# Deeper software pipeline for the three attention layers and the relation layer: one more slot of lookahead, later normalisation, reordered work per engine

A Trainium2 kernel in raw Bass, reviewed for correctness before it was run.

## The reference

~~~python
import numpy as np
import jax
import jax.numpy as jnp
def _softmax(x, axis=-1):
    return jax.nn.softmax(x, axis=axis)
def _gelu(x):
    return jax.nn.gelu(x, approximate=True)
def _silu(x):
    return jax.nn.silu(x)
def _sigmoid(x):
    return jax.nn.sigmoid(x)
def _layernorm(x, axis=-1, eps=1e-05):
    m = jnp.mean(x, axis=axis, keepdims=True)
    v = jnp.var(x, axis=axis, keepdims=True)
    return (x - m) / jnp.sqrt(v + eps)
def _scatter_add(tgt, idx, src, axis=0):
    return tgt.at[idx].add(src)
def _segment_sum(src, seg, n):
    return jax.ops.segment_sum(src, seg, n)
kernel_name = 'mk_adj_resnorm_d4_adj_r2_89043f'
def setup_inputs(seed: int=0):
    np.random.seed(seed)
    _w = jnp.asarray
    def _rec_inputs():
        import jax
        import jax.numpy as jnp
        _gk = jax.random.key(seed)
        x = -0.0002928 + 1 * jax.random.normal(jax.random.fold_in(_gk, 1), (16, 512, 128), jnp.float32)
        _w = (1.0 + jnp.arange(512, dtype=jnp.float32)) ** (-0.5)
        _w = _w / _w.mean()
        _pij = jnp.clip(0.03125 * _w[:, None] * _w[None, :], 0.0, 1.0)
        _a = jax.random.uniform(jax.random.fold_in(_gk, 2), (16, 512, 512)) < _pij
        adj = _a.astype(jnp.int32)
        return (x, adj)
    x, adj = _rec_inputs()
    def _L0_gnn_setup():
        import jax, jax.numpy as jnp
        import numpy as np
        NEG_INF = -1000000000.0
        LEAKY_SLOPE = 0.2
        key = jax.random.key(seed)
        k1, k2, k3, k4 = jax.random.split(key, 4)
        B, N, D_in, D_out = (8, 1024, 128, 128)
        x = jax.random.normal(k1, (B, N, D_in), dtype=jnp.float32)
        adj_matrix = jax.random.randint(k2, (B, N, N), 0, 2, dtype=jnp.int32)
        W = jax.random.normal(k3, (D_out, D_in), dtype=jnp.float32) / np.sqrt(D_in)
        a = jax.random.normal(k4, (1, 2 * D_out), dtype=jnp.float32) / np.sqrt(2 * D_out)
        return {'x': x, 'adj_matrix': adj_matrix, 'W': W, 'a': a}
    _L0_gnn_all = _L0_gnn_setup()
    _L0_gnn_in = {k: v for k, v in _L0_gnn_all.items() if k in ('W', 'a')}
    del _L0_gnn_all
    def _L1_gnn_setup():
        import jax, jax.numpy as jnp
        import numpy as np
        B, N, F_IN, F_OUT = (8, 1024, 128, 128)
        ALPHA = 0.2
        NEG_BIG = -9000000000000000.0
        key = jax.random.key(seed)
        k1, k2, k3, k4 = jax.random.split(key, 4)
        x = jax.random.normal(k1, (B, N, F_IN), dtype=jnp.float32)
        adj = jax.random.randint(k2, (B, N, N), 0, 2, dtype=jnp.int32)
        gain = 1.414
        lim_W = gain * np.sqrt(6.0 / (F_IN + F_OUT))
        W = jax.random.uniform(k3, (F_IN, F_OUT), dtype=jnp.float32, minval=-lim_W, maxval=lim_W)
        lim_a = gain * np.sqrt(6.0 / (2 * F_OUT + 1))
        a = jax.random.uniform(k4, (2 * F_OUT, 1), dtype=jnp.float32, minval=-lim_a, maxval=lim_a)
        return {'x': x, 'adj': adj, 'W': W, 'a': a}
    _L1_gnn_all = _L1_gnn_setup()
    _L1_gnn_in = {k: v for k, v in _L1_gnn_all.items() if k in ('W', 'a')}
    del _L1_gnn_all
    def _L2_gnn_setup():
        import jax, jax.numpy as jnp
        import numpy as np
        B, N, IN_F, OUT_F = (8, 1024, 128, 128)
        ALPHA = 0.2
        NEG_INF = -1000000000.0
        key = jax.random.key(seed)
        ks = jax.random.split(key, 8)
        h = jax.random.normal(ks[0], (B, N, IN_F), dtype=jnp.float32)
        adj = jax.random.randint(ks[1], (B, N, N), 0, 2, dtype=jnp.int32)
        W_w = jax.random.normal(ks[2], (OUT_F, IN_F), dtype=jnp.float32) * (1.414 / np.sqrt(IN_F + OUT_F))
        W_b = jnp.zeros((OUT_F,), dtype=jnp.float32)
        ai_w = jax.random.normal(ks[3], (1, OUT_F), dtype=jnp.float32) * (1.414 / np.sqrt(OUT_F + 1))
        ai_b = jnp.zeros((1,), dtype=jnp.float32)
        aj_w = jax.random.normal(ks[4], (1, OUT_F), dtype=jnp.float32) * (1.414 / np.sqrt(OUT_F + 1))
        aj_b = jnp.zeros((1,), dtype=jnp.float32)
        return {'h': h, 'adj': adj, 'W_w': W_w, 'W_b': W_b, 'ai_w': ai_w, 'ai_b': ai_b, 'aj_w': aj_w, 'aj_b': aj_b}
    _L2_gnn_all = _L2_gnn_setup()
    _L2_gnn_in = {k: v for k, v in _L2_gnn_all.items() if k in ('W_w', 'W_b', 'ai_w', 'ai_b', 'aj_w', 'aj_b')}
    del _L2_gnn_all
    def _L3_gnn_setup():
        import jax, jax.numpy as jnp
        import numpy as np
        B, N, D_IN, D_OUT, R = (8, 1024, 128, 128, 4)
        key = jax.random.key(seed)
        k1, k2, k3, k4 = jax.random.split(key, 4)
        x = jax.random.normal(k1, (B, N, D_IN), dtype=jnp.float32)
        adj = jnp.zeros((1,), dtype=jnp.float32)
        relation = jax.random.randint(k2, (B, N, N), 0, R + 1, dtype=jnp.int32)
        weight = jax.random.normal(k3, (R, D_IN, D_OUT), dtype=jnp.float32) * 0.05
        bias = jax.random.normal(k4, (D_OUT,), dtype=jnp.float32) * 0.05
        return {'x': x, 'adj': adj, 'relation': relation, 'weight': weight, 'bias': bias}
    _L3_gnn_all = _L3_gnn_setup()
    _L3_gnn_in = {k: v for k, v in _L3_gnn_all.items() if k in ('adj', 'weight', 'bias')}
    del _L3_gnn_all
    return {'x': x, 'adj': adj, 'L0_gnn_W': _L0_gnn_in['W'], 'L0_gnn_a': _L0_gnn_in['a'], 'L1_gnn_W': _L1_gnn_in['W'], 'L1_gnn_a': _L1_gnn_in['a'], 'L2_gnn_W_w': _L2_gnn_in['W_w'], 'L2_gnn_W_b': _L2_gnn_in['W_b'], 'L2_gnn_ai_w': _L2_gnn_in['ai_w'], 'L2_gnn_ai_b': _L2_gnn_in['ai_b'], 'L2_gnn_aj_w': _L2_gnn_in['aj_w'], 'L2_gnn_aj_b': _L2_gnn_in['aj_b'], 'L3_gnn_adj': _L3_gnn_in['adj'], 'L3_gnn_weight': _L3_gnn_in['weight'], 'L3_gnn_bias': _L3_gnn_in['bias']}
def reference(x, adj, L0_gnn_W, L0_gnn_a, L1_gnn_W, L1_gnn_a, L2_gnn_W_w, L2_gnn_W_b, L2_gnn_ai_w, L2_gnn_ai_b, L2_gnn_aj_w, L2_gnn_aj_b, L3_gnn_adj, L3_gnn_weight, L3_gnn_bias):
    import jax
    import jax.numpy as jnp
    def _L0_gnn_ref(x, adj_matrix, W, a):
        import jax, jax.numpy as jnp
        import numpy as np
        NEG_INF = -1000000000.0
        LEAKY_SLOPE = 0.2
        h = jnp.einsum('bnd,od->bno', x, W)
        D = h.shape[-1]
        a_left, a_right = (a[0, :D], a[0, D:])
        e = (h @ a_left)[:, :, None] + (h @ a_right)[:, None, :]
        e = jnp.where(e > 0, e, LEAKY_SLOPE * e)
        e = jnp.where(adj_matrix == 0, NEG_INF, e)
        alpha = jax.nn.softmax(e, axis=-1)
        return jnp.einsum('bij,bjd->bid', alpha, h)
    def _L1_gnn_ref(x, adj, W, a):
        import jax, jax.numpy as jnp
        import numpy as np
        B, N, F_IN, F_OUT = (8, 1024, 128, 128)
        ALPHA = 0.2
        NEG_BIG = -9000000000000000.0
        h = jnp.einsum('bnf,fo->bno', x, W)
        a1 = a[:F_OUT, 0]
        a2 = a[F_OUT:, 0]
        s1 = h @ a1
        s2 = h @ a2
        e = jax.nn.leaky_relu(s1[:, :, None] + s2[:, None, :], negative_slope=ALPHA)
        att = jnp.where(adj > 0, e, jnp.float32(NEG_BIG))
        att = jax.nn.softmax(att, axis=1)
        h_prime = jnp.einsum('bij,bjo->bio', att, h)
        return jax.nn.elu(h_prime)
    def _L2_gnn_ref(h, adj, W_w, W_b, ai_w, ai_b, aj_w, aj_b):
        import jax, jax.numpy as jnp
        import numpy as np
        B, N, IN_F, OUT_F = (8, 1024, 128, 128)
        ALPHA = 0.2
        NEG_INF = -1000000000.0
        Wh = jnp.einsum('bni,oi->bno', h, W_w) + W_b
        Wh1 = jnp.einsum('bnf,of->bno', Wh, ai_w) + ai_b
        Wh2 = jnp.einsum('bnf,of->bno', Wh, aj_w) + aj_b
        e = Wh1 + jnp.swapaxes(Wh2, 1, 2)
        e = jnp.where(e >= 0, e, ALPHA * e)
        attention = jnp.where(adj > 0, e, NEG_INF)
        attention = jax.nn.softmax(attention, axis=2)
        h_hat = jnp.einsum('bnm,bmf->bnf', attention, Wh)
        return jax.nn.elu(h_hat)
    def _L3_gnn_ref(x, adj, relation, weight, bias):
        import jax, jax.numpy as jnp
        import numpy as np
        B, N, D_IN, D_OUT, R = (8, 1024, 128, 128, 4)
        rel_ids = jnp.arange(1, weight.shape[0] + 1, dtype=relation.dtype)
        masks = (relation[None] == rel_ids[:, None, None, None]).astype(x.dtype)
        h = jnp.einsum('rbnm,bmd->rbnd', masks, x)
        y = jnp.einsum('rbnd,rdo->bno', h, weight)
        return y + bias
    x = _layernorm(x + _L0_gnn_ref(x, adj, L0_gnn_W, L0_gnn_a), axis=-1)
    x = _layernorm(x + _L1_gnn_ref(x, adj, L1_gnn_W, L1_gnn_a), axis=-1)
    x = _layernorm(x + _L2_gnn_ref(x, adj, L2_gnn_W_w, L2_gnn_W_b, L2_gnn_ai_w, L2_gnn_ai_b, L2_gnn_aj_w, L2_gnn_aj_b), axis=-1)
    x = _layernorm(x + _L3_gnn_ref(x, L3_gnn_adj, adj, L3_gnn_weight, L3_gnn_bias), axis=-1)
    return x
_drawn_inputs = setup_inputs
def setup_inputs(seed=0):
    import zlib
    import numpy as np
    out = dict(_drawn_inputs(seed))
    spreads = {'L2_gnn_W_b': (0.0, 0.1)}
    factors = {'L3_gnn_bias': 4.1}
    for name, (base, spread) in spreads.items():
        noise = np.random.default_rng([zlib.crc32(name.encode()), seed]).standard_normal(out[name].shape)
        drawn = base * np.exp(spread * noise) if base else spread * noise
        out[name] = jnp.asarray(drawn.astype(out[name].dtype))
    for name, factor in factors.items():
        out[name] = (out[name] * factor).astype(out[name].dtype)
    return out
~~~

## The kernel before

This version passed the check below.

Parts that the change does not touch are left out, as marked.

~~~python
from contextlib import ExitStack
import concourse.bass as bass
from concourse import mybir
F32 = mybir.dt.float32
BF16 = mybir.dt.bfloat16
I32 = mybir.dt.int32
ALU = mybir.AluOpType
ACT = mybir.ActivationFunctionType
AX = mybir.AxisListType
P = 128
G = 16
N = 512
D = 128
C = N // P
REL = 4
EPS = 1e-5
SLOPE = 0.2
R_MAX = 5.5e34
TINY = 1e-37
LAYERS = 3
UNROLL = 4
S1, S2, DEG = 129, 130, 131
LOOP_END = 13
TILT, FULL, BIAS, Z, RZ = 3, 4, 5, 6, 7
class Item:
    def __init__(self, l, g, r):
        self.l, self.g, self.r, self.b = l, g, r % 4, r % 2
        self.done = g + (G * l + 1)
        self.of_layer = g + 1
def item(n):
    return Item(n // G, n % G, n % G) if n >= 0 else None
def build(nc, x, adj, adj_rows, w0, w0t, a0, w1, w1t, a1, w2, w2t, a2, b2, ab2, w3, b3, out):
    ctx = ExitStack()
    with ctx:
        def sb(name, shape, dt=F32):
            return ctx.enter_context(nc.sbuf_tensor(name, shape, dt))
        def pb(name, shape, dt=F32):
            return ctx.enter_context(nc.psum_tensor(name, shape, dt))
        sems = {}
        def sem(name):
            if name not in sems:
                sems[name] = ctx.enter_context(nc.semaphore(name))
            return sems[name]
        X = sb("X", [P, G, C, D])
        MT = sb("MT", [P, G, C, N], BF16)
# ... lines 46 to 50 left out
        x_cur = sb("x_cur", [P, 2, C, D])
        xT = sb("xT", [P, 2, N])
        x_sum = sb("x_sum", [P, 2])
        hx = sb("hx", [P, 4, C, 132])
# ... lines 55 to 61 left out
        neg_d = sb("neg_d", [P, 2, C])
        q_rows = sb("q_rows", [P, 2, N])
        edge = sb("edge", [P, C, N])
        PT = sb("PT", [P, 2, C, N])
# ... lines 66 to 76 left out
        neg_mean = sb("neg_mean", [P, 2, C])
        offset = sb("offset", [P, 2, C])
        elu_low_arg = sb("elu_low_arg", [P, C, D])
        split = sb("split", [P, 4, 3, C, D], BF16)
        rest = sb("rest", [P, C, D])
        ident = sb("ident", [P, P])
        ones_bf = sb("ones_bf", [P, 1], BF16)
# ... lines 84 to 97 left out
        ab2_sb = sb("ab2_sb", [P, 2])
        shift_k = sb("shift_k", [P, 3])
        b2_a = sb("b2_a", [P, 2])
        b2_ab = sb("b2_ab", [P, 2])
        shift_add = sb("shift_add", [P, LAYERS, 3])
        flag_int = sb("flag_int", [P, 1], I32)
        xT_ps = pb("xT_ps", [P, N])
        h_ps = pb("h_ps", [P, C, 256])
        rows_ps = pb("rows_ps", [P, N])
        o_ps = [pb(f"o_ps{b}", [P, C, 256]) for b in range(2)]
        h_mean_ps = h_ps[:, 2:4, 132:196]
        smax_ps = h_ps[:, 0:2, 132:196]
        block = ctx.enter_context(nc.Block())
        def pipeline(eng, slot, first, layers):
            last = first + G * layers
            n = first - 3
            while n <= last:
                start = 5 if n < G else 1
                if n >= first and n % G == start:
                    l = n // G
                    with eng.Fori(start, LOOP_END - UNROLL + 1, UNROLL) as i:
                        for u in range(UNROLL):
                            slot(lambda k, u=u: Item(l, i + (u + k), start + u + k + 4), None)
                    n += LOOP_END - start
                else:
                    slot(lambda k, n=n: item(n + k) if first <= n + k < last else None, n)
                    n += 1
        def halves(it):
            return it.of_layer + (G if it.l == 2 else 0)
        def landed(it):
            return 16 * (it.g // 4 + 1) if isinstance(it.g, int) else it.g * 4 + (16 - 4 * it.r)
        def settle(eng):
            eng.wait_ge(sem("ready"), 1)
        def not_binary(eng):
            eng.wait_ge(sem("flag"), 1)
            return eng.value_load(flag_int[0:1, 0:1], min_val=0, max_val=1) > 0
        @block.sync
        def _(sp):
            for l, (w, wb, a) in enumerate(((w0t, w0, a0), (w1, w1t, a1), (w2t, w2, a2))):
# ... lines 137 to 142 left out
            def load(it):
                settle(sp)
                if not isinstance(it.g, int) or it.g >= 2:
                    sp.wait_ge(sem("mask"), it.of_layer - 2)
                    sp.wait_ge(sem("flag_sum"), it.of_layer - 2)
                sp.dma_start(adj_in[:, it.b, :, :], adj[it.g, :, :, :]).then_inc(sem(f"adj_in{it.r}"), 16)
            for n in range(4):
                sp.dma_start(X[:, 4 * n:4 * n + 4, :, :], x[4 * n:4 * n + 4, :, :, :].rearrange("g p c d -> p g c d"))\
                    .then_inc(sem(f"x_in{n}"), 16)
            def copy_x(it):
                if it.l == 0:
                    for quarter in range(4) if not isinstance(it.g, int) else (0,):
                        sp.wait_ge(sem(f"x_in{quarter}"), 16)
                settle(sp)
                if not isinstance(it.g, int) or it.l > 0 or it.g >= 2:
                    sp.wait_ge(sem("xT_ps"), it.done - 2)
                sp.dma_start(x_cur[:, it.b, :, :], X[:, it.g, :, :]).then_inc(sem(f"x_cur{it.r}"), 16)
            def copy_layer(l):
                with sp.Fori(0, G - UNROLL + 1, UNROLL) as i:
                    for u in range(UNROLL):
                        copy_x(Item(l, i + u, u))
# ... lines 164 to 197 left out
        W_IN = 16 * 12
        @block.gpsimd
        def _(pool):
# ... lines 201 to 208 left out
            def mean_and_residual(it):
# ... lines 210 to 213 left out
                if it.l in (0, 2):
                    pool.wait_ge(sem("h_mean"), halves(it))
                    if it.l == 0:
                        pool.wait_ge(sem("empty_row"), it.of_layer)
                    pool.tensor_tensor(mean_term[:, it.b, :, :],
                                       h_mean[:, it.b, :].unsqueeze(1).broadcast_to([P, C, D]),
# ... lines 220 to 233 left out
            def scale_h(it):
                pool.wait_ge(sem("rz_col"), it.of_layer)
                pool.wait_ge(sem("att"), it.done - 2)
                pool.tensor_tensor(h_scaled[:, it.b, :, :], hx[:, it.r, :, 1:1 + D],
# ... lines 238 to 276 left out
            with pool.If(not_binary(pool)):
                with pool.Fori(0, G) as g:
                    pool.wait_ge(sem("x_new"), g + (G * 2 + 1))
                    pool.wait_ge(sem("rel_x_new"), g + 1)
                    pool.tensor_copy(x_cur[:, 0, :, :], X[:, g, :, :]).then_inc(sem("rel_x_cur"), 1)
# ... lines 282 to 288 left out
        def _(pe):
# ... lines 290 to 297 left out
            def transpose_x(x_sem, done, b):
# ... lines 299 to 301 left out
                return last
            def next_transpose(it):
                if not isinstance(it.g, int) or it.l > 0 or it.g >= 1:
                    pe.wait_ge(sem("xT"), it.done - 1)
                transpose_x(sem(f"x_cur{it.r}"), landed(it) + 4 * G * it.l, it.b).then_inc(sem("xT_ps"), 1)
            def project(it):
                pe.wait_ge(sem("xT"), it.done)
                if it.l < LAYERS:
                    if not isinstance(it.g, int) or it.l > 0 or it.g >= 1:
                        pe.wait_ge(sem("hx"), it.done - 1)
                        pe.wait_ge(sem("smax"), it.done - 1)
                elif not isinstance(it.g, int) or it.g >= 1:
                    pe.wait_ge(sem("split_rest"), it.of_layer - 1)
                if it.l == 0:
                    pe.wait_ge(sem("mask"), it.of_layer)
                for c in range(C):
                    lhsT = xT[:, it.b, c * P:(c + 1) * P]
# ... lines 319 to 331 left out
                last.then_inc(sem("h_ps"), 1)
            def spread_max(it):
                pe.wait_ge(sem("smax_own"), it.done)
                pe.transpose(smax_ps, smax_own[:, it.b:it.b + 1].broadcast_to([P, P]), ident[:])\
                    .then_inc(sem("smax_ps"), 1)
            def spread_rows(it):
                if it.l == 1:
                    pe.wait_ge(sem("hx"), it.done)
                else:
                    pe.wait_ge(sem("factors"), halves(it))
                if not isinstance(it.g, int) or it.l > 0 or it.g >= 1:
                    pe.wait_ge(sem("edge"), (it.done - 1) * C)
                for c in range(C):
                    col = hx[:, it.r, c, S1:S1 + 1] if it.l == 1 else factors[:, it.b, 0, c:c + 1]
                    last = pe.transpose(rows_ps[:, c * P:(c + 1) * P], col.broadcast_to([P, P]), ident[:])
                last.then_inc(sem("rows_ps"), 1)
            def attend(it, ics):
                if ics[0] == 0:
                    pe.wait_ge(sem("PT"), it.done * C)
                    if it.l == 1:
                        pe.wait_ge(sem("h_scaled"), it.of_layer)
                for ic in ics:
                    for jc in range(C):
                        lhsT = PT[:, it.b, jc, ic * P:(ic + 1) * P]
                        if it.l == 1:
                            last = pe.matmul(o_ps[it.b][:, ic, 1:1 + D], lhsT, h_scaled[:, it.b, jc, :],
                                             start=(jc == 0), stop=(jc == C - 1))
                        else:
                            last = pe.matmul(o_ps[it.b][:, ic, 0:1 + D], lhsT, hx[:, it.r, jc, 0:1 + D],
                                             start=(jc == 0), stop=(jc == C - 1))
                if ics[-1] == C - 1:
                    last.then_inc(sem("att"), 1)
            def attention_slot(at, n):
                if at(1):
                    spread_rows(at(1))
                if at(2):
                    project(at(2))
                if n == G - 2:
                    pe.wait_ge(sem("flag_own"), 1)
                    pe.wait_ge(sem("xT"), at(2).done)
                    pe.transpose(xT_ps[:, 0:P], flag_own[:, 0:1].broadcast_to([P, P]), ident[:])\
                        .then_inc(sem("flag_ps"), 1)
                    pe.wait_ge(sem("flag_max"), 1)
                if at(3):
                    next_transpose(at(3))
                if at(0):
                    attend(at(0), (0, 1))
                if at(2):
                    spread_max(at(2))
                if at(0):
                    attend(at(0), (2, 3))
            def relate(o, g, r, first, final):
                for ic in range(C):
                    for jc in range(C):
                        for part in range(3):
                            last = pe.matmul(o[:, ic, 1:1 + D], MT[:, g, jc, ic * P:(ic + 1) * P],
                                             split[:, r, part, jc, :], start=(first and jc == 0 and part == 0),
                                             stop=(final and jc == C - 1 and part == 2),
                                             skip_group_check=not (first and final))
                return last
            def relation_slot(at, n):
                if at(2):
                    project(at(2))
                if at(3):
                    next_transpose(at(3))
                if at(0):
                    it = at(0)
                    pe.wait_ge(sem("split"), it.of_layer)
                    pe.wait_ge(sem("y_sum"), it.done - 2)
                    relate(o_ps[it.b], it.g, it.r, True, True).then_inc(sem("att"), 1)
            pipeline(pe, attention_slot, 0, LAYERS)
            pe.wait_ge(sem("w_late"), 32)
            pe.wait_ge(sem("y_sum"), G * LAYERS)
            with pe.If(not_binary(pe)):
                with pe.Fori(0, G) as g:
                    transpose_x(sem("rel_x_cur"), g + 1, 0).then_inc(sem("rel_xT_ps"), 1)
                    pe.wait_ge(sem("rel_xT"), g + 1)
                    for r in range(REL):
                        pe.wait_ge(sem("rel_split_rest"), g * REL + (r + 1))
                        for c in range(C):
                            last = pe.matmul(h_ps[:, c, 0:D], xT[:, 0, c * P:(c + 1) * P], w_rel[:, r, :],
                                             start=True, stop=True)
                        last.then_inc(sem("rel_h_ps"), 1)
                        pe.wait_ge(sem("rel_split"), g * REL + (r + 1))
                        pe.wait_ge(sem("rel_mask"), g * REL + (r + 1))
                        relate(o_ps[0], g, 0, True, True).then_inc(sem("rel_att"), 1)
            with pe.Else():
                pipeline(pe, relation_slot, G * LAYERS, 1)
        @block.scalar
        def _(act):
            act.wait_ge(sem("wa_ps"), 1)
            for l in range(LAYERS):
                act.copy(wx[:, l, D:D + 2], xT_ps[:, 2 * l:2 * l + 2])
            act.copy(b2_a[:, :], xT_ps[:, 6:8]).then_inc(sem("wa"), 1)
            act.wait_ge(sem("ones"), 1)
            def take_xT(it):
                act.wait_ge(sem("xT_ps"), it.done)
                if not isinstance(it.g, int) or it.l > 0 or it.g >= 2:
                    act.wait_ge(sem("h_ps"), it.done - 2)
                extra = dict(accum_out=x_sum[:, it.b:it.b + 1]) if it.l in (0, 2) else {}
                act.activation(xT[:, it.b, :], xT_ps[:], ACT.Copy, **extra).then_inc(sem("xT"), 1)
            def take_h(it):
                act.wait_ge(sem("h_ps"), it.done)
                if it.l == LAYERS:
                    act.copy(split[:, it.r, 0, :, :], h_ps[:, :, 0:D]).then_inc(sem("split_hi"), 1)
                    return
                if it.l in (0, 2):
                    if not isinstance(it.g, int) or it.l > 0 or it.g >= 2:
                        act.wait_ge(sem("mean_raw"), halves(it) - 2)
                    act.activation(h_mean[:, it.b, :].rearrange("p (e d) -> p e d", e=2), h_mean_ps, ACT.Copy,
                                   scale=1.0 / N).then_inc(sem("h_mean"), 1)
                width = 131 if it.l == 0 else 130
                act.copy(hx[:, it.r, :, 1:1 + width], h_ps[:, :, 0:width]).then_inc(sem("hx"), 1)
            def node_factors(it):
                act.wait_ge(sem("shifts"), halves(it))
                for f, (s, scale) in enumerate(((S1, 1 - SLOPE), (S2, 1.0), (S2, SLOPE))):
                    last = act.activation(factors_raw[:, it.b, f, :], hx[:, it.r, :, s], ACT.Exp,
                                          scale=scale, bias=shifts[:, it.b, f:f + 1])
                last.then_inc(sem("factors_raw"), 1)
            def edges(it, cs):
                if cs[0] == 0:
                    act.wait_ge(sem("rows_ps"), it.done)
                    if it.l == 1:
                        if not isinstance(it.g, int) or it.g >= 1:
                            act.wait_ge(sem("edge_lin"), (it.of_layer - 1) * C)
                        act.copy(q_rows[:, 0, :], rows_ps[:])
                        act.activation(q_rows[:, 1, :], rows_ps[:], ACT.Copy, scale=SLOPE)\
                            .then_inc(sem("rows_taken"), 1)
                        act.wait_ge(sem("col_bias"), it.of_layer)
                    else:
                        act.wait_ge(sem("neg_d"), halves(it))
                for c in cs:
                    if it.l == 1:
                        act.wait_ge(sem("edge_lin"), (it.of_layer - 1) * C + (c + 1))
                        act.activation(edge[:, c, :], edge[:, c, :], ACT.Exp, bias=col_tmp[:, it.b, BIAS, c:c + 1],
                                       scale=col_tmp[:, it.b, FULL, c:c + 1]).then_inc(sem("edge"), 1)
                    else:
                        if not isinstance(it.g, int) or it.l > 0 or it.g >= 1:
                            act.wait_ge(sem("PT"), (it.done - 2) * C + (c + 1))
                        act.activation(edge[:, c, :], rows_ps[:], ACT.Relu, bias=neg_d[:, it.b, c:c + 1],
                                       scale=factors[:, it.b, 1, c:c + 1]).then_inc(sem("edge"), 1)
            def elu(it):
                if it.l == 1:
                    act.wait_ge(sem("att"), it.done)
                    src = o_ps[it.b][:, :, 1:1 + D]
                else:
                    act.wait_ge(sem("y_lin"), it.of_layer)
                    src = y[:, it.b, :, :]
                act.activation(elu_low_arg[:, :, :], src, ACT.Relu, scale=-1.0).then_inc(sem("elu_low_arg"), 1)
                act.wait_ge(sem("elu_low_arg"), it.done - G)
                act.wait_ge(sem("y_sum"), it.done - 1)
                act.activation(elu_exp[:, :, :], elu_low_arg[:, :, :], ACT.Exp, scale=-1.0)\
                    .then_inc(sem("elu_exp"), 1)
            def normalize(b, g, offset_sem, done, name):
                act.wait_ge(offset_sem, done)
                for c in range(C):
                    last = act.activation(X[:, g, c, :], y[:, b, c, :], ACT.Identity, bias=offset[:, b, c:c + 1],
                                          scale=rstd[:, b, c:c + 1])
                last.then_inc(sem(name), 1)
            def flag(it):
                act.wait_ge(sem(f"adj_in{it.r}"), landed(it))
                if not isinstance(it.g, int) or it.g >= 1:
                    act.wait_ge(sem("flag_sum"), it.of_layer - 1)
                act.activation(square_out[:, :], adj_in[:, it.b, :, :].rearrange("p c i -> p (c i)"), ACT.Square,
                               bias=minus_half[:, 0:1], accum_out=flag_sum[:, it.g, :])\
                    .then_inc(sem("flag_sum"), 1)
            def attention_slot(at, n):
                if at(-1) and at(-1).l == 1:
                    elu(at(-1))
                if at(1):
                    edges(at(1), (0, 1))
                if at(2):
                    take_h(at(2))
                if at(-1) and at(-1).l == 2:
                    elu(at(-1))
                if at(1):
                    edges(at(1), (2, 3))
                if at(3):
                    take_xT(at(3))
                if at(3) and at(3).l == 0:
                    flag(at(3))
                if at(2) and at(2).l in (0, 2):
                    node_factors(at(2))
                if at(-1):
                    normalize(at(-1).b, at(-1).g, sem("offset"), at(-1).done, "x_new")
            def relation_slot(at, n):
                if at(2):
                    take_h(at(2))
                if at(3):
                    take_xT(at(3))
                if at(2):
                    it = at(2)
                    act.wait_ge(sem("split_rest"), it.of_layer)
                    act.copy(split[:, it.r, 1, :, :], rest[:, :, :]).then_inc(sem("split_mid"), 1)
                if at(-1):
                    it = at(-1)
                    normalize(it.b, it.g, sem("offset"), it.done, "x_new")
                    settle(act)
                    act.wait_ge(sem("x_new"), it.done)
                    act.dma_start(out[it.g, :, :, :], X[:, it.g, :, :]).then_inc(sem("out"), 16)
            pipeline(act, attention_slot, 0, LAYERS)
            with act.If(not_binary(act)):
                with act.Fori(0, G) as g:
                    act.wait_ge(sem("rel_xT_ps"), g + 1)
                    act.copy(xT[:, 0, :], xT_ps[:]).then_inc(sem("rel_xT"), 1)
                    for r in range(REL):
                        act.wait_ge(sem("rel_h_ps"), g * REL + (r + 1))
                        act.copy(split[:, 0, 0, :, :], h_ps[:, :, 0:D]).then_inc(sem("rel_split_hi"), 1)
                        act.wait_ge(sem("rel_split_rest"), g * REL + (r + 2))
                        act.copy(split[:, 0, 1, :, :], rest[:, :, :]).then_inc(sem("rel_split_mid"), 1)
                    normalize(0, g, sem("rel_offset"), g + 1, "rel_x_new")
            with act.Else():
                pipeline(act, relation_slot, G * LAYERS, 1)
                act.wait_ge(sem("out"), 16 * G)
        @block.vector
        def _(dve):
            dve.memset(minus_half[:], -0.5)
            dve.memset(ones_bf[:], 1.0).then_inc(sem("ready"), 1)
            dve.memset(shift_add[:], 0.0)
            for f, value in enumerate((1 - SLOPE, -1.0, -SLOPE)):
                dve.memset(shift_k[:, f:f + 1], value)
            dve.memset(hx[:, :, :, 0:1], 1.0).then_inc(sem("ones"), 1)
# ... lines 554 to 556 left out
            dve.wait_ge(sem("ones"), 1)
            dve.tensor_scalar(shift_add[:, 2, 0:1], b2_ab[:, 0:1], b2_ab[:, 1:2], 1 - SLOPE, ALU.add,
                              ALU.mult).then_inc(sem("shift_add"), 1)
            dve.wait_ge(sem("shift_add"), 1)
            def mask(it):
                dve.wait_ge(sem(f"adj_in{it.r}"), landed(it))
                dve.tensor_scalar(MT[:, it.g, :, :], adj_in[:, it.b, :, :], 0, None, ALU.not_equal)\
                    .then_inc(sem("mask"), 1)
            def own_max(it):
                dve.wait_ge(sem("hx"), it.done)
                if it.l == 0:
                    dve.tensor_scalar(empty_row[:, it.g, :], hx[:, it.r, :, DEG], 0.0, None, ALU.is_equal)\
                        .then_inc(sem("empty_row"), 1)
                s = S1 if it.l == 1 else S2
                dve.tensor_reduce(smax_own[:, it.b:it.b + 1], hx[:, it.r, :, s], AX.X, ALU.max)\
                    .then_inc(sem("smax_own"), 1)
            def node_shifts(it):
                dve.wait_ge(sem("smax_ps"), it.done)
                dve.tensor_reduce(smax[:, it.b:it.b + 1], smax_ps, AX.XY, ALU.max).then_inc(sem("smax"), 1)
# ... lines 576 to 583 left out
                dve.tensor_scalar(t[:, 0, :], r, smax[:, it.b:it.b + 1], -1.0, ALU.add, ALU.mult)\
                    .then_inc(sem("neg_z"), 1)
                dve.tensor_scalar(t[:, TILT, :], r, -(1 - SLOPE), None, ALU.mult).then_inc(sem("tilt"), 1)
                dve.wait_ge(sem("neg_z"), it.of_layer)
                dve.scalar_tensor_tensor(out=t[:, 1, :], in0=t[:, 0, :], scalar=SLOPE, in1=t[:, 0, :],
                                         op0=ALU.mult, op1=ALU.min).then_inc(sem("neg_m"), 1)
                dve.wait_ge(sem("neg_m"), it.of_layer)
                dve.tensor_tensor(t[:, 2, :], t[:, 1, :], r, ALU.add).then_inc(sem("r_minus_m"), 1)
            def node_factors(it):
                dve.wait_ge(sem("factors_raw"), halves(it))
                dve.tensor_scalar(factors[:, it.b, :, :], factors_raw[:, it.b, :, :], R_MAX, TINY, ALU.min,
# ... lines 595 to 598 left out
            def column_terms(it):
                t = col_tmp[:, it.b, :, :]
                dve.tensor_scalar(t[:, FULL, :], empty_col[:, it.g, :], -1.0, 1.0, ALU.mult, ALU.add)\
                    .then_inc(sem("col_full"), 1)
                dve.wait_ge(sem("col_full"), it.of_layer)
                dve.wait_ge(sem("r_minus_m"), it.of_layer)
                dve.tensor_tensor(t[:, BIAS, :], t[:, 2, :], t[:, FULL, :], ALU.mult).then_inc(sem("col_bias"), 1)
                dve.wait_ge(sem("rows_taken"), it.of_layer)
                for c in range(C):
                    dve.scalar_tensor_tensor(out=edge[:, c, :], in0=q_rows[:, 1, :], scalar=t[:, TILT, c:c + 1],
                                             in1=q_rows[:, 0, :], op0=ALU.add, op1=ALU.max)\
                        .then_inc(sem("edge_lin"), 1)
            def weights(it, cs):
                if cs[0] == 0 and (not isinstance(it.g, int) or it.l > 0 or it.g >= 2):
                    dve.wait_ge(sem("att"), it.done - 2)
# ... lines 614 to 625 left out
            def column_sums(it):
# ... lines 627 to 630 left out
                elif it.l == 1:
                    t = col_tmp[:, it.b, :, :]
                    dve.tensor_scalar(t[:, Z, :], t[:, Z, :], TINY, None, ALU.max).then_inc(sem("z_col"), 1)
                    dve.wait_ge(sem("z_col"), it.of_layer)
                    dve.reciprocal(t[:, RZ, :], t[:, Z, :]).then_inc(sem("rz_col"), 1)
            def take_out(it):
                o = o_ps[it.b]
                dve.wait_ge(sem("att"), it.done)
                if not isinstance(it.g, int) or it.l > 0 or it.g >= 2:
                    dve.wait_ge(sem("x_new"), it.done - 2)
                if it.l in (0, 2):
                    dve.tensor_scalar(z_row[:, it.b, :], o[:, :, 0], TINY, None, ALU.max).then_inc(sem("z_row"), 1)
                    dve.wait_ge(sem("z_row"), halves(it))
                    dve.reciprocal(rz_row[:, it.b, :], z_row[:, it.b, :]).then_inc(sem("rz_row"), 1)
# ... lines 645 to 647 left out
                    else:
                        dve.wait_ge(sem("mean_term"), it.of_layer)
                    add = residual if it.l == 0 else mean_term
                    for c in range(C):
                        last = dve.scalar_tensor_tensor(out=y[:, it.b, c, :], in0=o[:, c, 1:1 + D],
                                                        scalar=rz_row[:, it.b, c:c + 1], in1=add[:, it.b, c, :],
                                                        op0=ALU.mult, op1=ALU.add)
                    last.then_inc(sem("y_sum" if it.l == 0 else "y_lin"), 1)
                elif it.l == 1:
                    add_elu(it, o[:, :, 1:1 + D])
# ... lines 658 to 665 left out
            def moments(b, y_sem, stats_sem, done, name):
# ... lines 667 to 675 left out
                dve.wait_ge(sem(name + "_own"), done)
                dve.tensor_scalar(neg_mean[:, b, :], mean_var[:, b, :, 0], -1.0, None, ALU.mult)\
                    .then_inc(sem(name), 1)
            def finish(it):
                moments(it.b, sem("y_sum"), sem("stats"), it.done, "mean_var")
            def rebuild_masks():
                dve.wait_ge(sem("h_ps"), G)
                dve.wait_ge(sem("residual"), G)
                dve.sem_inc(sem("rebuild_taken"), 1)
                with dve.Fori(0, G) as g:
                    dve.wait_ge(sem("rebuild_in"), g * 32 + 32)
                    binary = square_out[:, :].rearrange("p (c i) -> p c i", c=C)
                    for side, empty in enumerate((empty_col, empty_row)):
                        if side:
                            dve.wait_ge(sem("rebuild_count"), g * 2 + 1)
                            dve.wait_ge(sem("rebuild_copied"), g + 1)
                        mark = dve.tensor_scalar(binary, adj_in[:, side, :, :], 0, None, ALU.is_gt)
                        mark.then_inc(sem("rebuild_taken" if side else "rebuild_mask"), 1)
                        if side:
                            dve.wait_ge(sem("rebuild_taken"), g + 2)
                        else:
                            dve.wait_ge(sem("rebuild_mask"), g + 1)
                            dve.tensor_copy(MT[:, g, :, :], binary).then_inc(sem("rebuild_copied"), 1)
                        dve.tensor_reduce(count[:, side, :], binary, AX.X, ALU.add).then_inc(sem("rebuild_count"), 1)
                        dve.wait_ge(sem("rebuild_count"), g * 2 + (side + 1))
                        dve.tensor_scalar(empty[:, g, :], count[:, side, :], 0.0, None, ALU.is_equal)\
                            .then_inc(sem("rebuild_done"), 1)
                dve.wait_ge(sem("rebuild_done"), 2 * G)
            def attention_slot(at, n):
                if n == G - 1:
                    with dve.If(not_binary(dve)):
                        rebuild_masks()
                if at(1) and at(1).l == 1:
                    column_terms(at(1))
                if at(-1):
                    take_out(at(-1))
                if at(-1) and at(-1).l != 2:
                    finish(at(-1))
                if at(3) and at(3).l == 0:
                    mask(at(3))
                if at(1):
                    weights(at(1), (0, 1))
                if at(2):
                    own_max(at(2))
                if at(-1) and at(-1).l == 2:
                    add_elu(at(-1), y[:, at(-1).b, :, :])
                    finish(at(-1))
                if at(1):
                    weights(at(1), (2, 3))
                    column_sums(at(1))
                if at(2):
                    node_shifts(at(2))
                if at(2) and at(2).l in (0, 2):
                    node_factors(at(2))
                if n == G - 3:
                    dve.wait_ge(sem("flag_sum"), G)
                    dve.tensor_reduce(flag_own[:, 0:1], flag_sum[:, :, 0], AX.X, ALU.max).then_inc(sem("flag_own"), 1)
                    dve.wait_ge(sem("flag_ps"), 1)
                    dve.tensor_reduce(flag_own[:, 1:2], xT_ps[:, 0:P], AX.X, ALU.max).then_inc(sem("flag_max"), 1)
                    dve.wait_ge(sem("flag_max"), 1)
                    dve.tensor_scalar(flag_int[:, :], flag_own[:, 1:2], 0.25 * C * N, None, ALU.is_gt)\
                        .then_inc(sem("flag"), 1)
            def relation_slot(at, n):
                if at(-1):
                    take_out(at(-1))
                if at(2):
                    it = at(2)
                    dve.wait_ge(sem("split_hi"), it.of_layer)
                    if not isinstance(it.g, int) or it.g >= 1:
                        dve.wait_ge(sem("split"), it.of_layer - 1)
                    dve.tensor_tensor(rest[:, :, :], h_ps[:, :, 0:D], split[:, it.r, 0, :, :], ALU.subtract)\
                        .then_inc(sem("split_rest"), 1)
                if at(-1):
                    finish(at(-1))
                if at(2):
                    dve.wait_ge(sem("split_mid"), it.of_layer)
                    dve.tensor_tensor(split[:, it.r, 2, :, :], rest[:, :, :], split[:, it.r, 1, :, :], ALU.subtract)\
                        .then_inc(sem("split"), 1)
            pipeline(dve, attention_slot, 0, LAYERS)
            with dve.If(not_binary(dve)):
                dve.sem_inc(sem("rel_adj_free"), 1)
                dve.sem_inc(sem("rel_x_new"), 1)
                dve.sem_inc(sem("rel_split_rest"), 1)
                with dve.Fori(0, G) as g:
                    dve.wait_ge(sem("rel_adj_in"), g * 16 + 16)
                    for r in range(REL):
                        n = g * REL + (r + 1)
                        last = dve.tensor_scalar(MT[:, g, :, :], adj_in[:, 0, :, :], r + 1, None, ALU.is_equal)
                        last.then_inc(sem("rel_mask"), 1)
                        dve.wait_ge(sem("rel_split_hi"), n)
                        dve.tensor_tensor(rest[:, :, :], h_ps[:, :, 0:D], split[:, 0, 0, :, :], ALU.subtract)\
                            .then_inc(sem("rel_split_rest"), 1)
                        dve.wait_ge(sem("rel_split_mid"), n)
                        dve.tensor_tensor(split[:, 0, 2, :, :], rest[:, :, :], split[:, 0, 1, :, :], ALU.subtract)\
                            .then_inc(sem("rel_split"), 1)
                        dve.wait_ge(sem("rel_att"), n)
                        if r == 0:
                            dve.wait_ge(sem("rel_residual"), g + 1)
                        else:
                            dve.wait_ge(sem("rel_sum"), g * (REL - 1) + r)
                        dve.tensor_tensor(y[:, 0, :, :], o_ps[0][:, :, 1:1 + D],
                                          residual[:, 0, :, :] if r == 0 else y[:, 0, :, :], ALU.add)\
                            .then_inc(sem("rel_total" if r == REL - 1 else "rel_sum"), 1)
                    dve.wait_ge(sem("rel_mask"), g * REL + REL)
                    dve.sem_inc(sem("rel_adj_free"), 1)
                    moments(0, sem("rel_total"), sem("rel_stats"), g + 1, "rel_mean_var")
            with dve.Else():
                pipeline(dve, relation_slot, G * LAYERS, 1)
def kernel(x, adj, L0_gnn_W, L0_gnn_a, L1_gnn_W, L1_gnn_a, L2_gnn_W_w, L2_gnn_W_b, L2_gnn_ai_w, L2_gnn_ai_b,
           L2_gnn_aj_w, L2_gnn_aj_b, L3_gnn_adj, L3_gnn_weight, L3_gnn_bias):
    import numpy as np
    import concourse.bacc as bacc
    from concourse.bass_utils import run_bass_kernel_spmd
    x, adj = np.asarray(x), np.asarray(adj)
# ... lines 790 to 804 left out
    args = [nc.dram_tensor(name, a.shape, mybir.dt.from_np(a.dtype), kind="ExternalInput").ap()
            for name, a in arrays.items()]
    out = nc.dram_tensor("out", (G, P, C, D), F32, kind="ExternalOutput").ap()
# ... lines 808 to 811 left out
~~~

## The change

The change takes more latency off the critical path of each slot. Transposing and masking now run four items ahead, projection and the node maximum three ahead, and normalisation two items behind. Inside a slot, work that feeds other engines is issued earlier: `spread_max`, `node_shifts` and `take_rows` come first, and projection sits between the two halves of `attend`. The hardware loop now covers slots 4 to 11 of every layer, so its bounds are the same for all layers.

~~~diff
--- before.py
+++ after.py
@@ -19,9 +19,9 @@
 TINY = 1e-37
 LAYERS = 3
 UNROLL = 4
 S1, S2, DEG = 129, 130, 131
-LOOP_END = 13
+LOOP_START, LOOP_END = 4, 12
 TILT, FULL, BIAS, Z, RZ = 3, 4, 5, 6, 7
 class Item:
     def __init__(self, l, g, r):
         self.l, self.g, self.r, self.b = l, g, r % 4, r % 2
@@ -109,17 +109,16 @@
         smax_ps = h_ps[:, 0:2, 132:196]
         block = ctx.enter_context(nc.Block())
         def pipeline(eng, slot, first, layers):
             last = first + G * layers
-            n = first - 3
-            while n <= last:
-                start = 5 if n < G else 1
-                if n >= first and n % G == start:
+            n = first - 4
+            while n <= last + 1:
+                if n >= first and n % G == LOOP_START:
                     l = n // G
-                    with eng.Fori(start, LOOP_END - UNROLL + 1, UNROLL) as i:
+                    with eng.Fori(LOOP_START, LOOP_END - UNROLL + 1, UNROLL) as i:
                         for u in range(UNROLL):
-                            slot(lambda k, u=u: Item(l, i + (u + k), start + u + k + 4), None)
-                    n += LOOP_END - start
+                            slot(lambda k, u=u: Item(l, i + (u + k), u + k + 4), None)
+                    n += LOOP_END - LOOP_START
                 else:
                     slot(lambda k, n=n: item(n + k) if first <= n + k < last else None, n)
                     n += 1
         def halves(it):
@@ -361,24 +360,24 @@
                                              start=(jc == 0), stop=(jc == C - 1))
                 if ics[-1] == C - 1:
                     last.then_inc(sem("att"), 1)
             def attention_slot(at, n):
+                if at(2):
+                    spread_max(at(2))
                 if at(1):
                     spread_rows(at(1))
-                if at(2):
-                    project(at(2))
                 if n == G - 2:
                     pe.wait_ge(sem("flag_own"), 1)
-                    pe.wait_ge(sem("xT"), at(2).done)
+                    pe.wait_ge(sem("xT"), at(3).done)
                     pe.transpose(xT_ps[:, 0:P], flag_own[:, 0:1].broadcast_to([P, P]), ident[:])\
                         .then_inc(sem("flag_ps"), 1)
                     pe.wait_ge(sem("flag_max"), 1)
-                if at(3):
-                    next_transpose(at(3))
+                if at(4):
+                    next_transpose(at(4))
                 if at(0):
                     attend(at(0), (0, 1))
-                if at(2):
-                    spread_max(at(2))
+                if at(3):
+                    project(at(3))
                 if at(0):
                     attend(at(0), (2, 3))
             def relate(o, g, r, first, final):
                 for ic in range(C):
@@ -389,12 +388,12 @@
                                              stop=(final and jc == C - 1 and part == 2),
                                              skip_group_check=not (first and final))
                 return last
             def relation_slot(at, n):
-                if at(2):
-                    project(at(2))
+                if at(4):
+                    next_transpose(at(4))
                 if at(3):
-                    next_transpose(at(3))
+                    project(at(3))
                 if at(0):
                     it = at(0)
                     pe.wait_ge(sem("split"), it.of_layer)
                     pe.wait_ge(sem("y_sum"), it.done - 2)
@@ -447,19 +446,20 @@
                 for f, (s, scale) in enumerate(((S1, 1 - SLOPE), (S2, 1.0), (S2, SLOPE))):
                     last = act.activation(factors_raw[:, it.b, f, :], hx[:, it.r, :, s], ACT.Exp,
                                           scale=scale, bias=shifts[:, it.b, f:f + 1])
                 last.then_inc(sem("factors_raw"), 1)
+            def take_rows(it):
+                act.wait_ge(sem("rows_ps"), it.done)
+                if not isinstance(it.g, int) or it.g >= 1:
+                    act.wait_ge(sem("edge_lin"), (it.of_layer - 1) * C)
+                act.copy(q_rows[:, 0, :], rows_ps[:])
+                act.activation(q_rows[:, 1, :], rows_ps[:], ACT.Copy, scale=SLOPE).then_inc(sem("rows_taken"), 1)
             def edges(it, cs):
                 if cs[0] == 0:
-                    act.wait_ge(sem("rows_ps"), it.done)
                     if it.l == 1:
-                        if not isinstance(it.g, int) or it.g >= 1:
-                            act.wait_ge(sem("edge_lin"), (it.of_layer - 1) * C)
-                        act.copy(q_rows[:, 0, :], rows_ps[:])
-                        act.activation(q_rows[:, 1, :], rows_ps[:], ACT.Copy, scale=SLOPE)\
-                            .then_inc(sem("rows_taken"), 1)
                         act.wait_ge(sem("col_bias"), it.of_layer)
                     else:
+                        act.wait_ge(sem("rows_ps"), it.done)
                         act.wait_ge(sem("neg_d"), halves(it))
                 for c in cs:
                     if it.l == 1:
                         act.wait_ge(sem("edge_lin"), (it.of_layer - 1) * C + (c + 1))
@@ -495,41 +495,43 @@
                 act.activation(square_out[:, :], adj_in[:, it.b, :, :].rearrange("p c i -> p (c i)"), ACT.Square,
                                bias=minus_half[:, 0:1], accum_out=flag_sum[:, it.g, :])\
                     .then_inc(sem("flag_sum"), 1)
             def attention_slot(at, n):
+                if at(1) and at(1).l == 1:
+                    take_rows(at(1))
                 if at(-1) and at(-1).l == 1:
                     elu(at(-1))
                 if at(1):
                     edges(at(1), (0, 1))
-                if at(2):
-                    take_h(at(2))
+                if at(2) and at(2).l in (0, 2):
+                    node_factors(at(2))
+                if at(4):
+                    take_xT(at(4))
                 if at(-1) and at(-1).l == 2:
                     elu(at(-1))
                 if at(1):
                     edges(at(1), (2, 3))
+                if at(-2):
+                    normalize(at(-2).b, at(-2).g, sem("offset"), at(-2).done, "x_new")
                 if at(3):
-                    take_xT(at(3))
-                if at(3) and at(3).l == 0:
-                    flag(at(3))
-                if at(2) and at(2).l in (0, 2):
-                    node_factors(at(2))
-                if at(-1):
-                    normalize(at(-1).b, at(-1).g, sem("offset"), at(-1).done, "x_new")
+                    take_h(at(3))
+                if at(4) and at(4).l == 0:
+                    flag(at(4))
             def relation_slot(at, n):
-                if at(2):
-                    take_h(at(2))
+                if at(4):
+                    take_xT(at(4))
                 if at(3):
-                    take_xT(at(3))
-                if at(2):
-                    it = at(2)
-                    act.wait_ge(sem("split_rest"), it.of_layer)
-                    act.copy(split[:, it.r, 1, :, :], rest[:, :, :]).then_inc(sem("split_mid"), 1)
-                if at(-1):
-                    it = at(-1)
+                    take_h(at(3))
+                if at(-2):
+                    it = at(-2)
                     normalize(it.b, it.g, sem("offset"), it.done, "x_new")
                     settle(act)
                     act.wait_ge(sem("x_new"), it.done)
                     act.dma_start(out[it.g, :, :, :], X[:, it.g, :, :]).then_inc(sem("out"), 16)
+                if at(3):
+                    it = at(3)
+                    act.wait_ge(sem("split_rest"), it.of_layer)
+                    act.copy(split[:, it.r, 1, :, :], rest[:, :, :]).then_inc(sem("split_mid"), 1)
             pipeline(act, attention_slot, 0, LAYERS)
             with act.If(not_binary(act)):
                 with act.Fori(0, G) as g:
                     act.wait_ge(sem("rel_xT_ps"), g + 1)
@@ -704,30 +706,29 @@
             def attention_slot(at, n):
                 if n == G - 1:
                     with dve.If(not_binary(dve)):
                         rebuild_masks()
+                if at(2):
+                    node_shifts(at(2))
                 if at(1) and at(1).l == 1:
                     column_terms(at(1))
                 if at(-1):
                     take_out(at(-1))
+                if at(2) and at(2).l in (0, 2):
+                    node_factors(at(2))
                 if at(-1) and at(-1).l != 2:
                     finish(at(-1))
-                if at(3) and at(3).l == 0:
-                    mask(at(3))
                 if at(1):
-                    weights(at(1), (0, 1))
-                if at(2):
-                    own_max(at(2))
+                    weights(at(1), (0, 1, 2, 3))
                 if at(-1) and at(-1).l == 2:
                     add_elu(at(-1), y[:, at(-1).b, :, :])
                     finish(at(-1))
                 if at(1):
-                    weights(at(1), (2, 3))
                     column_sums(at(1))
-                if at(2):
-                    node_shifts(at(2))
-                if at(2) and at(2).l in (0, 2):
-                    node_factors(at(2))
+                if at(4) and at(4).l == 0:
+                    mask(at(4))
+                if at(3):
+                    own_max(at(3))
                 if n == G - 3:
                     dve.wait_ge(sem("flag_sum"), G)
                     dve.tensor_reduce(flag_own[:, 0:1], flag_sum[:, :, 0], AX.X, ALU.max).then_inc(sem("flag_own"), 1)
                     dve.wait_ge(sem("flag_ps"), 1)
@@ -735,20 +736,19 @@
                     dve.wait_ge(sem("flag_max"), 1)
                     dve.tensor_scalar(flag_int[:, :], flag_own[:, 1:2], 0.25 * C * N, None, ALU.is_gt)\
                         .then_inc(sem("flag"), 1)
             def relation_slot(at, n):
-                if at(-1):
-                    take_out(at(-1))
-                if at(2):
-                    it = at(2)
+                if at(3):
+                    it = at(3)
                     dve.wait_ge(sem("split_hi"), it.of_layer)
                     if not isinstance(it.g, int) or it.g >= 1:
                         dve.wait_ge(sem("split"), it.of_layer - 1)
                     dve.tensor_tensor(rest[:, :, :], h_ps[:, :, 0:D], split[:, it.r, 0, :, :], ALU.subtract)\
                         .then_inc(sem("split_rest"), 1)
                 if at(-1):
+                    take_out(at(-1))
                     finish(at(-1))
-                if at(2):
+                if at(3):
                     dve.wait_ge(sem("split_mid"), it.of_layer)
                     dve.tensor_tensor(split[:, it.r, 2, :, :], rest[:, :, :], split[:, it.r, 1, :, :], ALU.subtract)\
                         .then_inc(sem("split"), 1)
             pipeline(dve, attention_slot, 0, LAYERS)
~~~

## The check

The check is the build for the chip, then a run in the instruction-level simulator with its race detector on. The run must end, and the outputs must be finite and agree with the reference within bounds. The ways it can end:

A. it passes
B. a data race: two accesses to the same memory (SBUF, PSUM or DRAM) that nothing orders, a PSUM bank conflict among them
C. a semaphore race: a wait that different increments can meet, or an increment or clear that is not ordered with a wait and can change what the wait sees
D. deadlock or hang: instructions wait on each other for ever, whether the build finds the cycle, the simulator stops, or the run times out
E. NaN or inf turns up in an output or on the way
F. wrong values: finite, but they differ from the reference by more than the check allows
G. a read of memory that was never written or still holds another tile's data, or an access out of bounds
H. the build refuses the kernel: no space, an operand or instruction that the hardware rules do not allow, or a check of the builder such as low-precision accumulation
I. the chip stops the program with an error

## The review, before the run

Slot n now handles these items:
- PE: `spread_max(n+2)`, `spread_rows(n+1)`, `next_transpose(n+4)`, half of `attend(n)`, `project(n+3)`, the other half.
- ACT: edges for n+1, `take_xT(n+4)`, `normalize(n-2)`, `take_h(n+3)`.
- DVE: `node_shifts(n+2)`, `take_out(n-1)`, `weights(n+1)`, `mask(n+4)`, `own_max(n+3)`.

**Loop bounds.** `Fori(4, 9, 4)` gives i = 4 and 8. With k from -2 to 4 and u from 0 to 3, g runs from 2 to 15, so it never leaves the layer. Every `g >= 2` guard that a dynamic item skips is true. i is a multiple of 4, so r = (u+k+4) % 4 equals g % 4 and `landed` holds. The range `first - 4` to `last + 1` gives 16 normalisations per layer. In the relation pass slots 50 to 65 issue 16 output DMAs, which matches `sem("out"), 16 * G`. Slots 13, 14 and 15 stay static.

**hx, four buffers.** `take_h(m+4)` overwrites `hx[r]` at ACT slot m+1. It waits on `h_ps` from `project(m+4)` at PE slot m+1, after both halves of `attend(m)` in slot m. PE finishes matmuls in program order, as the Trainium skill's TensorE page says. `split` is safe in the same way: `relate(m)` precedes `project(m+4)`.

**h_ps banks.** `smax_ps` shares a bank with chunks 0 and 1. `spread_max(m)` waits for `smax_own`, which follows `hx(m)`. `project(m+1)` waits for `hx` and `smax` at `done - 1`. No two engines meet in the bank.

**Other PSUM.** `next_transpose` waits for `xT` at `done - 1`. `rows_ps` is held by `edge`. `o_ps[b]` is rewritten only after PT(m), which DVE produces after `take_out(m-2)`.

**Two-deep buffers.**
- `xT` and `x_sum`: `take_xT(m)` waits for project(m-2).
- `y`: `take_out(m)` waits for x_new(m-2), produced at ACT slot m while `take_out(m)` is at DVE slot m+1.
- `shifts`, `factors` and the rows of `col_tmp` that the edges use: the readers of item m on ACT and PE finish before DVE reaches slot m, because `weights(m)` waited for its edges.
- `q_rows`: `take_rows` keeps its `edge_lin` wait.

**X between layers.** `copy_x(m)` shows no `x_new` wait and relies on `xT_ps` reaching m-1. That follows `take_xT(m-3)` at ACT slot m-7, after normalize(m-10). It needs m-16, so the margin falls from 8 items to 6 but holds.

**Cycles.** `take_h(n+3)` needs `mean_raw(n+1)`. If Pool first waits for y_sum(n-1) to reuse its buffer, that comes from DVE slot n before `own_max(n+3)`, and needs only ACT work placed before `take_h`. In layer 2, `elu` and edges (2,3) precede `take_h`, so the merged `weights(0,1,2,3)` followed by `add_elu` closes no loop. The old layer 2 order already forced Pool to do the mean of m before the offset of m-1, provided Pool computes the offset. The new schedule needs the same.

**Relation slot.** DVE rebinds `it` only under `at(3)`, and ACT rebinds it after `at(-2)`. `rest` stays guarded by `split` and `split_mid`.

**Least trusted: the flag handshake.** DVE slot 13 waits for `flag_ps`. PE sends it in slot 14 after `pe.wait_ge(sem("xT"), at(3).done)`, which is xT >= 18, item 17. ACT takes item 17 in slot 13, and `smax_own(16)`, `factors(15)` and `edge` = 60 are all available, so the visible engines close.

Item 17 must also be copied by SP before `flag` exists; formerly only item 16 had to be. The SP order after `copy_layer` is not shown. If SP tested the flag after exactly one layer 1 copy, this would hang. Two or more early copies, or the rebuild on another queue, are fine. `copy_x(17)` itself needs only xT_ps >= 16, reached in PE slot 11.

**Numerics and build.** Every item runs the same operations on the same operands, with no new shape, dtype or uninitialised column.

Chances: A 0.73, B 0.06, C 0.02, D 0.13, E 0.01, F 0.02, G 0.01, H 0.01, I 0.01.

Forecast: A.

## The result

The version failed with a data race.

~~~text
RaceCondition: Single-core race (core 0)
WRITE(elu_low_arg) without proper synchronization with prior op READ(elu_low_arg) which is Activation instruction #448, but this WRITE is only synchronized with Activation instructions through #447.
Prior Instruction I-6159 : ACT Activation wait:S[y_sum]>=29 out=[dt.float32@elu_exp_set:[[512, 128], [1, 512]]] in=[dt.float32@elu_low_arg_set:[[512, 128], [1, 512]], 0, -1, 0] func=ActivationFunctionType.Exp  update:S[elu_exp]++1
Current Instruction I-6186 : ACT Activation wait:S[att]>=31 out=[dt.float32@elu_low_arg_set:[[512, 128], [1, 512]]] in=[dt.float32@o_ps0_set+1:[[1024, 128], [256, 4], [1, 128]], 0, -1, 0] func=ActivationFunctionType.Relu  update:S[elu_low_arg]++1
~~~

## The repair

A later version passed the same check. Against the failing version:

~~~diff
--- before.py
+++ after.py
@@ -471,18 +471,20 @@
                         act.activation(edge[:, c, :], rows_ps[:], ACT.Relu, bias=neg_d[:, it.b, c:c + 1],
                                        scale=factors[:, it.b, 1, c:c + 1]).then_inc(sem("edge"), 1)
             def elu(it):
                 if it.l == 1:
                     act.wait_ge(sem("att"), it.done)
                     src = o_ps[it.b][:, :, 1:1 + D]
                 else:
                     act.wait_ge(sem("y_lin"), it.of_layer)
                     src = y[:, it.b, :, :]
+                if not isinstance(it.g, int) or it.l > 1 or it.g >= 1:
+                    act.wait_ge(sem("elu_exp"), it.done - (G + 1))
                 act.activation(elu_low_arg[:, :, :], src, ACT.Relu, scale=-1.0).then_inc(sem("elu_low_arg"), 1)
                 act.wait_ge(sem("elu_low_arg"), it.done - G)
                 act.wait_ge(sem("y_sum"), it.done - 1)
                 act.activation(elu_exp[:, :, :], elu_low_arg[:, :, :], ACT.Exp, scale=-1.0)\
                     .then_inc(sem("elu_exp"), 1)
             def normalize(b, g, offset_sem, done, name):
                 act.wait_ge(offset_sem, done)
                 for c in range(C):
                     last = act.activation(X[:, g, c, :], y[:, b, c, :], ACT.Identity, bias=offset[:, b, c:c + 1],
~~~

## Why

`elu_low_arg` exists once: `sb("elu_low_arg", [P, C, D])`. In `elu`, a Relu writes it and an Exp reads it. The waits between them are `act.wait_ge(sem("elu_low_arg"), it.done - G)` and `act.wait_ge(sem("y_sum"), it.done - 1)`. Both come after the Relu, so neither protects the buffer from the next item's Relu. The wait before the Relu, `att` in layer 1, is there for the source in PSUM.

Before the change, the protection lay outside `elu`. The same ACT slot ended with `normalize(at(-1).b, at(-1).g, sem("offset"), at(-1).done, "x_new")`. The offset of an item depends on its `y_sum`, which needs that item's Exp. The part of `add_elu` that waits for the Exp and the code that computes `offset` are left out, so both links are inferred. ACT therefore could not reach the next slot's Relu before the last Exp had finished. The change makes it `normalize(at(-2).b, ...)`, so that wait now covers an item one older.

The message fits. The prior Exp waits for `y_sum` at 29, so done is 30: item 29 (layer 1, g 13), run in slot 30. The current Relu waits for `att` at 31, so done is 31: item 30 (g 14, bank set 0), run in slot 31. The coverage "through #447" fits the Relu of item 29, which ACT itself waited for. Exp #448 is just beyond it.

Earlier pairs of layer 1 stay ordered by accident. In a slot n of layer 1, ACT first runs `take_rows(n+1)`, which waits for `rows_ps`. PE issues `spread_max(n+2)` before `spread_rows(n+1)`. That waits for `smax_own` of n+2, which DVE issues at the end of its slot n-1, after `take_out(n-2)`. So `rows_ps` implies that the Exp of n-2 is done when `elu(n-1)` begins.

In slot 31, `at(1)` is item 32 of layer 2, so `if at(1) and at(1).l == 1` skips `take_rows`. The remaining waits reach too little, as far as they are printed:
- `att` of item 30 needs PT of item 30, from DVE slot 29, and `project(33)`, which needs `smax` of item 32 from the start of DVE slot 30. That comes before `take_out(29)`. It also needs `h_scaled` of item 30 from Pool, whose slot order is left out; by the report that gave no order either.
- `col_bias` and `edge_lin` of item 31, waited for in slot 30, come from `column_terms(31)`, which DVE also runs before `take_out(29)`.
- The `offset` waited for in slot 30 is item 28's.

By the printed lines the pair 30 to 31 in slot 32 looks equally bare, but Pool's lines are left out and the run stopped at the first report. In layer 2 the wait for `y_lin` comes before the Relu, and DVE issues it after `add_elu` of the previous item, so that layer was ordered.

The repair adds, before the Relu, `act.wait_ge(sem("elu_exp"), it.done - (G + 1))`. The Exp of item m brings `elu_exp` to done - 16, so done - 17 is exactly the previous item. For item 30 it is 14, reached by item 29's Exp. The condition `it.l > 1 or it.g >= 1` skips only the first item, which has no predecessor. This cures the missing order, because the wait is on the reader's own completion. It is redundant where `rows_ps` or `y_lin` already gave the order. No line of the repair is unrelated, and the version with it passed.

## On a chip

Harm looks unlikely but was not run on a chip: both instructions are on ScalarE, whose queue the Trainium skill's page "PSUM — Partial Sum Buffer" calls strict FIFO, and the code puts several other activations (edges, `take_xT`, `normalize`, `take_h`) between the Exp and the next Relu. The skill pages measure stale same-engine reads after writes, not a write after a read at this distance, so the checker objects to an order that no semaphore states rather than to a shown corruption.

## The review in hindsight

The review forecast A and gave B 0.06. Its buffer list under "Two-deep buffers" goes through `xT`, `x_sum`, `y`, `shifts`, `factors`, `col_tmp` and `q_rows`; the single-copy `elu_low_arg` never appears. `elu` is weighed only for cycles: "In layer 2, `elu` and edges (2,3) precede `take_h`, so the merged `weights(0,1,2,3)` followed by `add_elu` closes no loop."

The review did follow the move of `normalize` to `at(-2)` for `y` and for X, but did not ask whether the old `offset` wait protected anything else. Three printed places raise that question: the declaration without a second copy, the `y_sum` wait placed after the Relu in `elu`, and the lost wait on `offset` of `at(-1)` between two calls of `elu`.

Following that pair to the end of layer 1 would then have met `if at(1) and at(1).l == 1`, where `take_rows` stops supplying the order in slot 31. The "least trusted" place, the flag handshake, was not what failed.

## What to carry to other kernels

When a stage of a software pipeline moves to a later slot, list every wait it carried and ask which single-copy buffers relied on that wait, including those used by only one engine. Check each write of such a buffer for a wait on its last reader placed before the write, not after it. Then repeat the check at layer boundaries, where a conditional stage drops out and takes an accidental ordering with it.
